# A change to a kernel

A Trainium2 kernel in Tile. Each change is traced through the code before it is run; then its result is given, and at the end why.

## The inputs

From the reference program:

~~~python
kernel_name = 'mk_pixart_seq_d2_seqx_r4_bf32a9'
~~~

The reference program's inputs, by name, type and shape:

~~~text
x: float32 [8, 512, 256]
cond_1024: float32 [8, 256]
ctx_768: float32 [8, 64, 192]
L0_xcond_adaln_w: float32 [2304, 256]
L0_xcond_adaln_b: float32 [2304]
L0_xcond_qn_w: float32 [16]
L0_xcond_qn_b: float32 [16]
L0_xcond_kn_w: float32 [16]
L0_xcond_kn_b: float32 [16]
L0_xcond_ca_in_w: float32 [768, 256]
L0_xcond_ca_in_b: float32 [768]
L0_xcond_ca_out_w: float32 [256, 256]
L0_xcond_ca_out_b: float32 [256]
L0_xcond_cond_w: float32 [256, 192]
L0_xcond_cond_b: float32 [256]
L0_xcond_w1: float32 [1024, 256]
L0_xcond_w3: float32 [1024, 256]
L0_xcond_w2: float32 [256, 1024]
L1_xcond_ln1_w: float32 [256]
L1_xcond_ln1_b: float32 [256]
L1_xcond_g1_w: float32 [256, 256]
L1_xcond_g1_b: float32 [256]
L1_xcond_b1_w: float32 [256, 256]
L1_xcond_b1_b: float32 [256]
L1_xcond_ln2_w: float32 [256]
L1_xcond_ln2_b: float32 [256]
L1_xcond_g2_w: float32 [256, 256]
L1_xcond_g2_b: float32 [256]
L1_xcond_b2_w: float32 [256, 256]
L1_xcond_b2_b: float32 [256]
L1_xcond_sa_wq: float32 [256, 1024]
L1_xcond_sa_wkv: float32 [256, 2048]
L1_xcond_sa_wo: float32 [1024, 256]
L1_xcond_sa_bo: float32 [256]
L1_xcond_ca_lnc_w: float32 [192]
L1_xcond_ca_lnc_b: float32 [192]
L1_xcond_ca_wq: float32 [256, 1024]
L1_xcond_ca_wkv: float32 [192, 2048]
L1_xcond_ca_wo: float32 [1024, 256]
L1_xcond_ca_bo: float32 [256]
L1_xcond_ff_w1: float32 [256, 1024]
L1_xcond_ff_b1: float32 [1024]
L1_xcond_ff_w2: float32 [1024, 256]
L1_xcond_ff_b2: float32 [256]
~~~

## The kernel

This version passes the check below. Parts that the changes do not touch are left out, as marked.

~~~python
from contextlib import ExitStack
import numpy as np
import concourse.bass as bass
import concourse.tile as tile
from concourse import mybir
from concourse.masks import make_identity
from concourse._compat import with_exitstack
F32 = mybir.dt.float32
I32 = mybir.dt.int32
AF = mybir.ActivationFunctionType
ALU = mybir.AluOpType
AX = mybir.AxisListType
ENG = mybir.EngineType
B, N, D, H, T, CD, FF = 8, 512, 256, 16, 64, 192, 1024
P = 128
NT = N // P
EPS0, EPS1 = 1e-6, 1e-5
HD0, HD1 = D // H, 64
DX = D + HD0
NPAIR = H // 2
_COLS = {}
_n = 0
for _name, _w in (("qw", 1), ("qb", 1), ("kw", 1), ("kb", 1), ("bq", 2), ("bk", 2), ("condb", 2),
                  ("ln1w", 2), ("ln1b", 2), ("ln2w", 2), ("ln2b", 2), ("lncw", 2), ("lncb", 2),
                  ("ffb1", 8), ("mask", 8), ("parity", 2)):
    _COLS[_name] = (_n, _n + _w)
    _n += _w
NCOL = _n
_ROWS = {n: (i * D, (i + 1) * D) for i, n in enumerate(("bv", "cab0", "sabo", "cabo", "ffb2"))}
SH_SA, SC_SA, G_SA, SH_CA, SC_CA, G_CA, SH_FF, SC_FF, G_FF = (i * D for i in range(9))
BOUND = 1e18
class Block:
    def __init__(self, scores, values):
        self.scores, self.values = scores, values
        self.before, self.after = [], []
def run_blocks(blocks, beside=None):
    beside = dict(beside or {})
    for fn in beside.pop(-1, []):
        fn()
    early, late = {}, {}
    for i, bl in enumerate(blocks):
        for lead, fn in bl.before:
            early.setdefault(max(i - lead, 0), []).append(fn)
        for lag, fn in bl.after:
            late.setdefault(i + 1 + lag, []).append(fn)
    i = 0
    while i <= len(blocks) or any(k >= i for k in (*late, *beside)):
        for fn in early.get(i, []):
            fn()
        if i < len(blocks):
            for fn in blocks[i].scores:
                fn()
        if 1 <= i <= len(blocks):
            for fn in blocks[i - 1].values:
                fn()
        for fn in (*late.get(i, []), *beside.get(i, [])):
            fn()
        i += 1
def fast_path(ctx: ExitStack, tc: tile.TileContext, a: dict, out: bass.AP):
    nc = tc.nc
    const = ctx.enter_context(tc.tile_pool(name="const", bufs=1))
    xpool = ctx.enter_context(tc.tile_pool(name="xpool", bufs=1))
    small = ctx.enter_context(tc.tile_pool(name="small", bufs=4))
    dram = ctx.enter_context(tc.tile_pool(name="dram", bufs=2, space=bass.MemoryType.DRAM))
    psum = ctx.enter_context(tc.tile_pool(name="psum", bufs=2, space=bass.MemoryType.PSUM))
# ... lines 66 to 71 left out
        return psum.tile([P, 512], F32, tag="D", name="ps_D", bufs=1)
    def bank_x():
        turns[0] += 1
        n = turns[0] % (2 + len(extra))
        if n < len(extra):
            return extra[n]()
        return psum.tile([P, 512], F32, tag="X", name="ps_X", bufs=2)
    extra.append(bank_d)
    def mm(o, lhsT, rhs, start=True, stop=True):
        nc.tensor.matmul(o, lhsT, rhs, start=start, stop=stop)
    ident = const.tile([P, P], F32, name="ident")
    make_identity(nc, ident)
    ones = const.tile([1, P], F32, name="ones")
    nc.gpsimd.memset(ones, 1.0)
    mhalf = const.tile([P, 64], F32, name="mhalf")
    nc.gpsimd.memset(mhalf, -0.5)
    cols = const.tile([P, NCOL], F32, name="cols")
# ... lines 89 to 91 left out
    chk = const.tile([P, 2, 128], F32, name="chk")
    nc.vector.memset(chk, 1.0)
# ... lines 94 to 97 left out
    def col(name):
        lo, hi = _COLS[name]
        return cols[:, lo:hi]
    def row(name):
        lo, hi = _ROWS[name]
        return rows[:, lo:hi]
    checks = [0]
    def check(src):
        c = checks[0]
        checks[0] += 1
        for i, op in enumerate((ALU.max, ALU.min)):
            nc.vector.tensor_reduce(chk[:, i, c : c + 1], src, AX.X, op)
    xs = [xpool.tile([P, NT, D], F32, name=f"x{b}") for b in range(B)]
    def load_x(b):
        nc.sync.dma_start(xs[b], a["x"][b].rearrange("(t p) d -> p t d", p=P))
    def load_w(name, place, p=P):
        w = wpool.tile([P, 2048], F32, tag=f"w{place}", name=f"w_{name}", bufs=1)
        k = a[name].shape[0] // p
# ... lines 116 to 127 left out
    def rstd_of(var, n, eps):
        r = small.tile([P, 64], F32, tag="rstd", name="rstd")
        nc.vector.tensor_scalar_add(r[:, :n], var, eps)
        nc.gpsimd.tensor_tensor(r[:, :n], r[:, :n], mhalf[:, :n], ALU.pow)
        return r
    def layernorm(dst, src, eps, parts=NT, width=D):
        st = small.tile([P, NT, 6], F32, tag="st", name="st")
        mv = small.tile([P, NT, 2], F32, tag="mv", name="mv")
        for t in range(parts):
            nc.vector.bn_stats(st[:, t, :], src[:, t, :])
            nc.vector.bn_aggr(mv[:, t, :], st[:, t, :])
        r = rstd_of(mv[:, :parts, 1], parts, eps)
        for t in range(parts):
            nc.vector.tensor_scalar(dst[:, t, :width], src[:, t, :], mv[:, t, 0:1], r[:, t : t + 1],
                                    ALU.subtract, ALU.mult)
    l0 = ctx.enter_context(ExitStack())
    keep0 = l0.enter_context(tc.tile_pool(name="keep0", bufs=1))
    modT = keep0.tile([P, 8, B], F32, name="modT")
    w_q0 = keep0.tile([P, 2, D], F32, name="w_q0")
    w_o0 = keep0.tile([P, 2, D], F32, name="w_o0")
    kb0 = keep0.tile([P, 2, B, 2, T], F32, name="kb0")
    vb0 = keep0.tile([P, B, NPAIR, 2, HD0], F32, name="vb0")
    qk_cols = keep0.tile([P, 2], F32, name="qk_cols")
    modd = dram.tile([B, 9 * D], F32, name="modd")
    sa0 = l0.enter_context(ExitStack())
    wk = sa0.enter_context(tc.tile_pool(name="sa0", bufs=2, side="right"))
    hs = [wk.tile([P, NT, H, 32], F32, name=f"h{i}", bufs=1) for i in range(2)]
# ... lines 155 to 245 stand in the diff
            mm(ps[:, :D], kvT[:, kc, t * P : (t + 1) * P], wv0[:, kc, :], kc == 0, kc == 1)
        pv = ps[:, :D].rearrange("p (h e d) -> p h e d", e=2, d=HD0)
        bv = row("bv").rearrange("p (h e d) -> p h e d", e=2, d=HD0)
        for i in range(2):
            r = slice(T * i, T * i + T)
# ... lines 251 to 261 stand in the diff
                                        ALU.add, ALU.mult)
                nc.vector.tensor_scalar(bm[:, k, :], gbT[:, lo + k, :], 1.0, col(wb)[:, k : k + 1],
                                        ALU.add, ALU.mult)
                nc.vector.tensor_tensor(bm[:, k, :], bm[:, k, :], gbT[:, lo + 2 + k, :], ALU.add)
    ctx_z = sp.tile([P, 4, CD], F32, name="ctx_z")
    def context1():
        for k in range(2):
            ps = bank_x()
            for t in range(4):
                nc.tensor.transpose(ps[:96, t * P : (t + 1) * P], ctx_z[:, t, k * 96 : (k + 1) * 96], ident)
            nc.vector.tensor_scalar(ctxzT[:, k, :], ps[:96, :], col("lncw")[:96, k : k + 1],
                                    col("lncb")[:96, k : k + 1], ALU.mult, ALU.add)
    def spread(dst, b, lo, n):
        nc.sync.dma_start(dst, modd[b : b + 1, lo : lo + n].to_broadcast([P, n]))
    def transposed(pool, z, b, am, bm, bufs=2):
        hT = pool.tile([P, 2, N], F32, tag="hT", name="hT", bufs=bufs)
        for k in range(2):
            ps = bank_x()
            for t in range(NT):
                nc.tensor.transpose(ps[:, t * P : (t + 1) * P], z[:, t, k * P : (k + 1) * P], ident)
            nc.scalar.activation(hT[:, k, :], ps, AF.Identity, bias=bm[:, k, b : b + 1], scale=am[:, k, b : b + 1])
        return hT
    def normed(pool, b, eps):
        z = pool.tile([P, NT, D], F32, tag="z", name="z", bufs=1)
        layernorm(z, xs[b], eps)
        return z
    def add_row(b, r):
        nc.gpsimd.tensor_tensor(xs[b], xs[b], r[:, None, :].to_broadcast([P, NT, D]), ALU.add)
# ... lines 290 to 293 left out
        ps = bank_x()
# ... lines 295 to 297 left out
    def add_to(b):
        def take(qp, ps):
            x = xs[b][:, 2 * qp : 2 * qp + 2, :]
            nc.vector.tensor_tensor(x, ps, x, ALU.add)
        return take
    def add_gated(pool, b, gate):
        def take(qp, ps):
            tmp = pool.tile([P, 2, D], F32, tag="tmp", name="tmp", bufs=1)
            nc.vector.tensor_tensor(tmp, ps, gate[:, None, :].to_broadcast([P, 2, D]), ALU.mult)
            x = xs[b][:, 2 * qp : 2 * qp + 2, :]
            nc.vector.tensor_tensor(x, x, tmp, ALU.add)
        return take
    def flat(d):
        v = d.rearrange({2: "h n -> (h n)", 3: "j e n -> (j e n)"}[len(d.shape)])
        return v.rearrange("(p i) -> p i", p=P)
    blocks = []
    beside = {}
    def at(i, fn):
        beside.setdefault(max(i, -1), []).append(fn)
    CYCLE = H + 2
    X0, X1 = 9, 13
# ... lines 319 to 367 stand in the diff
            lo = c * P + par * HD0
            for t in range(NT):
                nc.tensor.transpose(ps[:, t * P : (t + 1) * P], s["z"][:, t, lo : lo + P], ident)
            q = wk.tile([P, N], F32, tag="q", name="q", bufs=2)
            k = wk.tile([P, N], F32, tag="k", name="k", bufs=2)
            nc.scalar.activation(q, ps, AF.Identity, bias=qk_cols[:, 1:2], scale=qk_cols[:, 0:1])
            nc.vector.tensor_scalar(k, ps, col("kw"), col("kb"), ALU.mult, ALU.add)
            s[g] = (q, k)
        def block(g, kt):
            c, par = divmod(g, 2)
            pr = {}
            def score():
                q, k = s[g]
                pss = [bank_s() for _ in range(2)]
                for j in range(4):
                    r = slice(32 * j, 32 * j + HD0)
                    mm(pss[j // 2][:, j % 2, :], k[r, kt * P : (kt + 1) * P], q[r, :])
                for u in range(2):
                    pr[u] = wk.tile([P, 2, N], F32, tag="p", name="p", bufs=4)
                    nc.scalar.activation(pr[u], pss[u], AF.Exp, scale=HD0 ** -0.5)
            def value():
                if kt == 0:
                    s["o", g] = bank_o()
                for j in range(4):
                    mm(s["o", g][32 * j : 32 * j + 32, :], s["h"][:, kt, 8 * c + 2 * j + par, :], pr[j // 2][:, j % 2, :],
# ... lines 393 to 398 left out
        def group_back(g):
            c, par = divmod(g, 2)
# ... lines 401 to 403 left out
            for t in range(NT):
                nc.tensor.transpose(ps[:, t * P : (t + 1) * P], s["oT", g][:, t * P : (t + 1) * P], ident)
            o = s["attn"][:, :, c * P : (c + 1) * P].rearrange("p t (j e d) -> p t j e d", j=4, e=2)[:, :, :, par, :]
            i = ps.rearrange("p (t j e) -> p t j e", t=NT, j=4)
            inv = small.tile([P, NT, 4], F32, tag="inv", name="inv")
            den = small.tile([P, NT, 4], F32, tag="den", name="den")
            nc.vector.tensor_copy(den, i[:, :, :, HD0])
            nc.vector.reciprocal(inv, den)
            nc.vector.tensor_tensor(o, i[:, :, :, 0:HD0], inv[:, :, :, None].to_broadcast([P, NT, 4, HD0]), ALU.mult)
            check(inv.rearrange("p t j -> p (t j)"))
            if g == 3:
                at_, x = s["attn"], xs[b]
                gate = s["bc"][:, None, 2 * D : 3 * D].to_broadcast([P, NT, D])
                nc.gpsimd.tensor_tensor(at_, at_, gate, ALU.mult)
                nc.gpsimd.tensor_tensor(x, x, at_, ALU.add)
        n = 0
        for g in range(4):
            for kt in range(NT):
                while n in (X0, X1):
                    n += 1
                i = base + n
# ... lines 425 to 441 stand in the diff
                            at(i - 4, lambda c=c: head_scale(c))
                if kt == 0:
                    at(i - 2, lambda g=g: queries_keys(g))
                if kt == NT - 1:
                    at(i + 1, lambda g=g: group_end(g))
                    at(i + 2, lambda g=g: group_back(g))
                n += 1
    def batch2(b):
        s = {}
        base = CYCLE * (b + 1)
        def prepare():
            s["gate"] = gate = wk2.tile([P, D], F32, tag="gate", name="gate", bufs=3)
            spread(gate, b, G_CA, D)
            s["z"] = normed(wk2, b, EPS0)
            gb = wk2.tile([P, D], F32, tag="gb", name="gb", bufs=1)
            nc.gpsimd.tensor_tensor(gb, gate, row("cab0"), ALU.mult)
            add_row(b, gb)
        def turn():
            s["hT"] = transposed(wk2, s["z"], b, modT[:, 2:4, :], modT[:, 0:2, :])
        def queries(c):
# ... lines 462 to 465 left out
            nc.vector.tensor_scalar_add(q, ps, col("bq")[:, c : c + 1])
        def block(c):
            def score():
                pss = [bank_s() for _ in range(2)]
                for j in range(4):
                    r = slice(32 * j, 32 * j + 32)
                    mm(pss[j // 2][:, j % 2, :], kb0[r, c, b, :, :].rearrange("p e t -> p (e t)"), s[c][r, :])
                for u in range(2):
                    s["p", c, u] = p = wk.tile([P, 2, N], F32, tag="p", name="p", bufs=4)
                    nc.scalar.activation(p, pss[u], AF.Exp, scale=HD0 ** -0.5)
            def value():
                o = bank_x()
                for j in range(4):
                    mm(o[32 * j : 32 * j + 32, :], vb0[:, b, 4 * c + j, :, :].rearrange("p e d -> p (e d)"),
# ... lines 480 to 493 left out
        def inverse(c):
# ... lines 495 to 500 left out
            nc.sync.dma_start(rb, rd.rearrange("j e n -> (j e) n")[:, None, :].to_broadcast([8, HD0, N]))
# ... lines 502 to 507 left out
        for c, n in enumerate((X0, X1)):
            blocks[base + n] = block(c)
            at(base + n + 3, lambda c=c: inverse(c))
            at(base + n + 5, lambda c=c: scaled(c))
        for qp in range(2):
            at(base + CYCLE + 1 + qp, lambda qp=qp: project_out(qp, lambda k: s["oT", k], w_o0, 2,
                                                            add_gated(wk2, b, s["gate"])))
    def batch3(b):
        s = {}
        base = CYCLE * (b + 2) + (3 if b in (B - 3, B - 2) else 0)
        def prepare():
            s["gate"] = gate = wk3.tile([P, D], F32, tag="gate3", name="gate3")
            spread(gate, b, G_FF, D)
            s["z"] = normed(wk2, b, EPS0)
        def turn():
            s["hT"] = transposed(wk2, s["z"], b, modT[:, 6:8, :], modT[:, 4:6, :])
        def up(f):
            if f == 0:
                s["hid"] = wk3.tile([P, 8, N], F32, tag="hid", name="hid", bufs=1)
            fs = slice(f * P, (f + 1) * P)
# ... lines 528 to 534 left out
            nc.scalar.activation(t, pss[0], AF.Tanh, scale=0.5)
            nc.vector.scalar_tensor_tensor(t, t, 1.0, pss[0], ALU.add, ALU.mult)
            nc.vector.tensor_tensor(s["hid"][:, f, :], pss[1], t, ALU.mult)
        def down(t):
            qp, j = divmod(t, 2)
            if j == 0:
                s["ps"] = bank_x()
            project_tile(s["ps"], j, lambda k: s["hid"][:, k, :], w_2, 8, t)
            if j == 1:
                add_gated(wk2, b, s["gate"])(qp, s["ps"].rearrange("p (j d) -> p j d", j=2))
        at(base + 5, prepare)
        at(base + 7, turn)
        for f in range(8):
            at(base + 8 + f, lambda f=f: up(f))
        for t in range(4):
            at(base + 16 + t, lambda t=t: down(t))
    blocks = [Block([], []) for _ in range(CYCLE * (B + 2))]
# ... lines 552 to 565 stand in the diff
        t1 = wk.tile([P, N], F32, tag="t1", name="t1")
        t2 = wk.tile([P, N], F32, tag="t2", name="t2")
        t1, t2 = (t[:, :].rearrange("p (j n) -> p j n", n=shape[-1]) for t in (t1, t2))
        nc.vector.tensor_tensor(t1, ps, c.to_broadcast(shape), ALU.mult)
        for i in range(2):
            src, d = slice(64 * i, 64 * i + 64), slice(64 - 64 * i, 128 - 64 * i)
            nc.vector.tensor_tensor(t2[d], ps[src], sn[src].to_broadcast([64, *shape[1:]]), ALU.mult)
        nc.gpsimd.tensor_tensor(dst, t1, t2, ALU.add)
    kv1_stack = ExitStack()
    kv1 = {}
    def open_keys1():
        kv1["pool"] = pool = kv1_stack.enter_context(tc.tile_pool(name="kv1", bufs=2))
        kv1["w"] = w = pool.tile([96, 2, H * HD1], F32, name="w_ck", bufs=1)
        load_k(w, a["ca_wk2"], 96)
        for n in ("rope_c", "rope_s2"):
            kv1[n] = t = pool.tile([P, T], F32, name=f"t_{n}", bufs=1)
            nc.sync.dma_start(t, a[n][:, 0:T])
    def keys1(p):
# ... lines 584 to 593 stand in the diff
        nonlocal wk2
        sp_stack.close()
        wk2 = l0.enter_context(tc.tile_pool(name="ca0", bufs=2))
        open_keys1()
    def open_ff():
        nonlocal wk3, w_1, w_3, w_2
        kv1_stack.close()
        wk3 = l0.enter_context(tc.tile_pool(name="ff0", bufs=2))
        w_1, w_3, w_2 = (wk3.tile([P, k, n // k], F32, tag=name, name=name, bufs=1)
                         for name, k, n in (("w_1", 2, 2048), ("w_3", 2, 2048), ("w_2", 8, 2048)))
        for w, name in ((w_1, "w1T"), (w_3, "w3T"), (w_2, "w2T")):
            load_k(w, a[name])
    def open_block1():
        nonlocal wpool, nk, rope_c, rope_s, w_sq, w_sk, w_sv, w_so
        sa0.close()
        wpool = ctx.enter_context(tc.tile_pool(name="wpool", bufs=5, side="right"))
        nk = ctx.enter_context(tc.tile_pool(name="nk", bufs=1, side="right"))
        rope_c, rope_s = load_table("rope_c", "c"), load_table("rope_s4", "s")
        w_sq = load_w("sa_wq4", 0)
        w_sk = load_w("sa_wk4", 1)
        w_sv = load_w("sa_wv", 2)
        w_so = load_w("sa_wo", 3)
    def first_norm():
        nonlocal ready
        ready = normed(nk, 0, EPS1)
        add_row(0, row("sabo"))
    def first_turn():
        nonlocal ready
        ready = transposed(nk, ready, 0, a1, b1, 1)
# ... lines 623 to 637 stand in the diff
    kvs = []
    def kv_first():
        w = wpool.tile([P, 2, NPAIR, 2, T], F32, tag="w4", name="kv", bufs=1)
        kvs.append((w[:, 0], w[:, 1]))
        return kvs[0]
    def load_kb(b):
        for i in range(4):
            r = slice(32 * i, 32 * i + 32)
            nc.sync.dma_start(kvs[b % 2][0][r, :, i % 2, :], k_d[r, :, b, :])
    def load_vb(b):
        for e in range(2):
            r = slice(64 * e, 64 * e + 64)
# ... lines 650 to 654 left out
        ps = bank_x()
# ... lines 656 to 660 left out
    with tc.tile_pool(name="ph4", bufs=2) as wk:
        NG = H // 4
# ... lines 663 to 665 left out
        def last(slot, fn):
            steps.setdefault(slot, []).append(fn)
        def batch4(b):
            s = {}
            base = 2 * NG * b
            def rows_():
                s["z"] = normed(nk, b, EPS1)
# ... lines 673 to 675 left out
            def values(half, ts):
                if ts[0] == 0:
                    s["v", half] = wk.tile([P, NT, 512], F32, tag="v", name="v")
                for t in ts:
                    ps = bank_x()
                    for k in range(2):
                        mm(ps, s["hT"][:, k, t * P : (t + 1) * P], w_sv[:, k, half * 512 : (half + 1) * 512],
                           k == 0, k == 1)
                    nc.scalar.copy(s["v", half][:, t, :], ps)
            def turned(g, w, tag, pss=None):
                even, odd = pss or (bank_x(), bank_x())
                for e, ps in enumerate((even, odd)):
# ... lines 688 to 694 left out
                nc.gpsimd.tensor_tensor(r[0], ec, os, ALU.subtract)
# ... lines 696 to 700 left out
            def score(g, kt):
                pss = [bank_s() for _ in range(2)]
                for e in range(2):
                    for j in range(4):
                        r = slice(32 * j, 32 * j + 32)
                        mm(pss[j // 2][:, j % 2, :], s["k", g][e][r, kt * P : (kt + 1) * P], s["q", g][e][r, :],
                           e == 0, e == 1)
                for u in range(2):
                    s["p", g, kt, u] = pr = wk.tile([P, 2, N], F32, tag="p", name="p", bufs=6)
                    nc.scalar.activation(pr, pss[u], AF.Exp, scale=HD1 ** -0.5)
# ... lines 711 to 754 left out
            def inverse_back(g):
                d = s["inv", g]
                for u in range(2):
                    s["rb", g, u] = rb = wk.tile([P, N], F32, tag="rb", name="rb", bufs=3)
                    for e in range(2):
                        queue(g).dma_start(rb[64 * e : 64 * e + 64, :],
                                           d[2 * u + e : 2 * u + e + 1, :].to_broadcast([64, N]))
            def scaled(g, engines=None):
                for u, eng in enumerate(engines or [nc.gpsimd] * 2):
                    o = s["oT", 2 * g + u]
                    eng.tensor_tensor(o, o, s["rb", g, u], ALU.mult)
            def out_tiles(qp):
                project_out(qp, lambda k: s["oT", k], w_so, 8, add_to(b))
            if b:
                last(base - 5, rows_)
                last(base - 3, turn)
                last(base - 3, lambda: queries(0))
                last(base - 2, lambda: values(0, (0, 1)))
                last(base - 2, lambda: keys(0))
# ... lines 774 to 832 left out
        with tc.manual_schedule(engines={ENG.PE, ENG.DVE, ENG.Activation, ENG.Pool}):
# ... lines 834 to 836 left out
    with tc.tile_pool(name="ph5", bufs=2) as wk:
        w_f1 = load_w("ff_w1", 1)
        w_f2 = load_w("ff_w2", 3)
        kvs.append(tuple(wk.tile([P, NPAIR, 2, T], F32, name=n, bufs=1) for n in ("kb", "vb")))
        turned_rows = {0: ready}
        def rows_(i):
# ... lines 843 to 877 left out
        def sums(b, half):
# ... lines 879 to 888 left out
            s["rec", half] = rec = wk.tile([P, 8 * N // P], F32, tag="rec", name="rec")
# ... lines 890 to 911 left out
            project_tile(s["ps"], t % 2, lhsT, w, 8, t)
# ... lines 913 to 1005 left out
        with tc.manual_schedule(engines={ENG.PE, ENG.DVE, ENG.Activation, ENG.Pool}):
# ... lines 1007 to 1011 left out
        self.before, self.after = [], []
# ... lines 1013 to 1034 left out
def general_path(ctx: ExitStack, tc: tile.TileContext, a: dict, out: bass.AP):
    nc = tc.nc
    const = ctx.enter_context(tc.tile_pool(name="const", bufs=1))
    xpool = ctx.enter_context(tc.tile_pool(name="xpool", bufs=1))
    wpool = ctx.enter_context(tc.tile_pool(name="wpool", bufs=7))
    small = ctx.enter_context(tc.tile_pool(name="small", bufs=4))
# ... lines 1041 to 1049 left out
    def bank_x():
        return bank("X", 2)
    def mm(o, lhsT, rhs, start=True, stop=True):
        nc.tensor.matmul(o, lhsT, rhs, start=start, stop=stop)
    ident = const.tile([P, P], F32, name="ident")
# ... lines 1055 to 1057 left out
    ones = const.tile([1, P], F32, name="ones")
    nc.gpsimd.memset(ones, 1.0)
    cols = const.tile([P, NCOL], F32, name="cols")
# ... lines 1061 to 1065 left out
    def col(name):
        lo, hi = _COLS[name]
        return cols[:, lo:hi]
    def row(name):
        lo, hi = _ROWS[name]
        return rows[:, lo:hi]
    xs = [xpool.tile([P, NT, D], F32, name=f"x{b}") for b in range(B)]
    def load_x(b):
        nc.sync.dma_start(xs[b], a["x"][b].rearrange("(t p) d -> p t d", p=P))
# ... lines 1075 to 1090 left out
    def layernorm(dst, src, eps, parts=NT, width=D):
        st = small.tile([P, NT, 6], F32, tag="st", name="st")
        mv = small.tile([P, NT, 2], F32, tag="mv", name="mv")
        for t in range(parts):
            nc.vector.bn_stats(st[:, t, :], src[:, t, :])
            nc.vector.bn_aggr(mv[:, t, :], st[:, t, :])
        r = rstd_of(mv[:, :parts, 1], parts, eps)
        for t in range(parts):
            nc.vector.tensor_scalar(dst[:, t, :width], src[:, t, :], mv[:, t, 0:1], r[:, t : t + 1],
                                    ALU.subtract, ALU.mult)
    l0 = ctx.enter_context(ExitStack())
    keep0 = l0.enter_context(tc.tile_pool(name="keep0", bufs=1))
    selb = keep0.tile([B, B, P], F32, name="selb")
    mod = keep0.tile([B, 9 * D], F32, name="mod")
    modT = keep0.tile([P, 8, B], F32, name="modT")
    kvT = keep0.tile([P, 2, B * T], F32, name="kvT")
    kT0 = keep0.tile([P, 2, B * T], F32, name="kT0")
    wv0 = keep0.tile([P, 2, D], F32, name="wv0")
    with tc.tile_pool(name="setup", bufs=1) as sp:
        cT = sp.tile([P, 2, B], F32, name="cT")
# ... lines 1111 to 1113 left out
        adaw = sp.tile([P, 2, 9 * D], F32, name="adaw")
        for lo, hi in ((0, 3 * D), (3 * D, 9 * D)):
            nc.sync.dma_start(adaw[:, :, lo:hi], a["adaln_wT"][:, lo:hi].rearrange("(k p) f -> p k f", p=P))
        load_x(0)
        ctx_in = sp.tile([P, 4, CD], F32, name="ctx_in")
        nc.sync.dma_start(ctx_in, a["ctx"].rearrange("(t p) d -> p t d", p=P))
        ctxT = sp.tile([96, 2, B * T], F32, name="ctxT")
        nc.sync.dma_start(ctxT, a["ctxT"].rearrange("(k p) t -> p k t", p=96))
        condw = sp.tile([96, 2, D], F32, name="condw")
        nc.sync.dma_start(condw, a["cond_wT"].rearrange("(k p) f -> p k f", p=96))
        wk0 = sp.tile([P, 2, D], F32, name="wk0")
# ... lines 1125 to 1128 left out
        gbw = sp.tile([P, 2, 4 * D], F32, name="gbw")
# ... lines 1130 to 1135 left out
        scT = sp.tile([P, 2, B], F32, name="scT")
        nc.scalar.activation(scT, cT, AF.Silu)
        def linear_rows(dst, xT, w, bias, width):
            for lo in range(0, width, 512):
                n = min(512, width - lo)
                ps = bank_x()
                for kc in range(2):
                    mm(ps[:B, :n], xT[:, kc, :], w[:, kc, lo : lo + n], kc == 0, False)
                mm(ps[:B, :n], ones[:, :B], bias[:, lo : lo + n], False, True)
                nc.scalar.copy(dst[:, lo : lo + n], ps[:B, :n])
        def to_columns(dst, src, chunks):
            ps = bank_t()
            for i, lo in enumerate(chunks):
                nc.tensor.transpose(ps[:, i * B : (i + 1) * B], src[:, lo : lo + P], ident[:B, :B])
            nc.vector.tensor_copy(dst.rearrange("p c b -> p (c b)"), ps[:, : len(chunks) * B])
# ... lines 1151 to 1153 left out
        for lo in (2, 6):
# ... lines 1155 to 1159 left out
            nc.vector.tensor_scalar_add(kvT[:, m, :], ps, col("condb")[:, m : m + 1])
# ... lines 1161 to 1164 left out
            nc.vector.tensor_scalar_add(kT0[:, m, :], ps, col("bk")[:, m : m + 1])
        gb = sp.tile([B, 4 * D], F32, name="gb")
        linear_rows(gb, cT, gbw, gbb, 4 * D)
        gbT = sp.tile([P, 8, B], F32, name="gbT")
        to_columns(gbT, gb, [k * P for k in range(8)])
        for (am, bm, lo, w, wb) in ((a1, b1, 0, "ln1w", "ln1b"), (a2, b2, 4, "ln2w", "ln2b")):
# ... lines 1171 to 1176 left out
        ctx_z = sp.tile([P, 4, CD], F32, name="ctx_z")
# ... lines 1178 to 1190 left out
    def spread(dst, b, lo, n):
        ps = bank_x()
        mm(ps[:, :n], selb[:, b, :], mod[:, lo : lo + n])
        nc.scalar.copy(dst, ps[:, :n])
    def softmax_rows(ps, p, den):
        nm = small.tile([P, 1], F32, tag="nm", name="nm")
        nc.vector.tensor_reduce(nm, ps, AX.X, ALU.max, negate=True)
        nc.scalar.activation(p, ps, AF.Exp, bias=nm, accum_out=den)
# ... lines 1199 to 1201 left out
        nc.vector.tensor_reduce(nm, sv, AX.X, ALU.max, negate=True)
# ... lines 1203 to 1209 left out
        ps = bank_t()
# ... lines 1211 to 1234 left out
    with tc.tile_pool(name="ph1", bufs=2) as wk:
        items = []
        def batch1(b):
            s = {}
            def norm():
                bc = wk.tile([P, 3 * D], F32, tag="bc", name="bc")
                spread(bc[:, 0 : 2 * D], b, SH_SA, 2 * D)
                spread(bc[:, 2 * D : 3 * D], b, G_SA, D)
                h = wk.tile([P, NT, DX], F32, tag="h", name="h")
                nc.gpsimd.memset(h[:, :, D:DX], 0.0)
                layernorm(h, xs[b], EPS0)
                hx = h[:, :, 0:D]
                nc.gpsimd.tensor_tensor(hx, hx, bc[:, None, D : 2 * D].to_broadcast([P, NT, D]), ALU.mult)
                nc.gpsimd.tensor_tensor(hx, hx, bc[:, None, 0:D].to_broadcast([P, NT, D]), ALU.add)
                z = wk.tile([P, NT, DX], F32, tag="zx", name="zx")
                nc.gpsimd.memset(z[:, :, D:DX], 0.0)
                hv = hx.rearrange("p t (h d) -> p t h d", d=HD0)
                zv = z[:, :, 0:D].rearrange("p t (h d) -> p t h d", d=HD0)
                mean = small.tile([P, NT, H], F32, tag="mean", name="mean", bufs=2)
                nc.vector.tensor_reduce(mean, hv, AX.X, ALU.add)
                nc.vector.tensor_scalar_mul(mean, mean, 1.0 / HD0)
                nc.vector.tensor_tensor(zv, hv, mean[:, :, :, None].to_broadcast([P, NT, H, HD0]), ALU.subtract)
                sq = wk.tile([P, NT, D], F32, tag="tok", name="sq")
                nc.scalar.activation(sq, z[:, :, 0:D], AF.Square)
                var = small.tile([P, NT, H], F32, tag="var", name="var", bufs=2)
                nc.vector.tensor_reduce(var, sq.rearrange("p t (h d) -> p t h d", d=HD0), AX.X, ALU.add)
                nc.vector.tensor_scalar_mul(var, var, 1.0 / HD0)
                r = rstd_of(var.rearrange("p t h -> p (t h)"), NT * H, EPS0)
                rv = r.rearrange("p (t h) -> p t h", t=NT)
                nc.vector.tensor_tensor(zv, zv, rv[:, :, :, None].to_broadcast([P, NT, H, HD0]), ALU.mult)
                s.update(bc=bc, h=h, z=z)
            def queries_keys(g):
                c, par = divmod(g, 2)
# ... lines 1268 to 1276 left out
            def head(g, j):
                c, par = divmod(g, 2)
                hd = 8 * c + 2 * j + par
# ... lines 1280 to 1313 left out
            def group_back(g):
                c, par = divmod(g, 2)
# ... lines 1316 to 1321 left out
                if g == 3:
                    at, x = s["attn"], xs[b]
                    gate = s["bc"][:, None, 2 * D : 3 * D].to_broadcast([P, NT, D])
# ... lines 1325 to 1336 left out
        qk_cols = keep0.tile([P, 2], F32, name="qk_cols")
# ... lines 1338 to 1344 left out
    with tc.tile_pool(name="ph2", bufs=2) as wk:
        items = []
        def batch2(b):
            s = {}
            def prepare():
                gate = wk.tile([P, D], F32, tag="gate", name="gate", bufs=3)
# ... lines 1351 to 1406 left out
                nc.vector.tensor_tensor(tmp, ps, s["gate"][:, None, :].to_broadcast([P, 2, D]), ALU.mult)
# ... lines 1408 to 1420 left out
    with tc.tile_pool(name="ph3", bufs=2) as wk:
        def prepare3(b):
            gate = wk.tile([P, D], F32, tag="gate", name="gate")
# ... lines 1424 to 1426 left out
        for b in range(B):
            gate, hT = ready
# ... lines 1429 to 1452 left out
    def rope(wk, ps, c, sn, shape, sums):
# ... lines 1454 to 1457 left out
        for i in range(4):
            src = slice(32 * i, 32 * i + 32)
# ... lines 1460 to 1463 left out
        ps = bank_x()
# ... lines 1465 to 1475 left out
    with tc.tile_pool(name="ph4", bufs=2) as wk:
        items = []
        def batch4(b):
            s = {}
            def norm():
                s["hT"] = normed_T(wk, xs[b], b, EPS1, a1, b1)
            def values(half, ts):
                if ts[0] == 0:
                    s["v", half] = wk.tile([P, NT, 512], F32, tag="v", name="v", bufs=3)
# ... lines 1485 to 1544 left out
    with tc.tile_pool(name="ph5", bufs=2) as wk:
        items = []
        def batch5(b):
            s = {}
            def norm():
                s["hT"] = normed_T(wk, xs[b], b, EPS1, a1, b1)
# ... lines 1551 to 1611 left out
    with tc.tile_pool(name="ph6", bufs=2) as wk:
# ... lines 1613 to 1635 left out
def _layout(inputs):
# ... lines 1637 to 1665 left out
    cols = np.zeros((P, NCOL), f)
    def put(name, v):
        lo, hi = _COLS[name]
# ... lines 1669 to 1704 left out
~~~

## The check

Each version is built for the chip and then run in the instruction-level simulator with its race detector on. The run must end, and the outputs must be finite and agree with the reference within bounds. A version can fail by a data race, a semaphore race, a deadlock, NaN or inf, wrong values, a read of memory that it has not written, or a refusal by the build. The simulator fills memory that was never written with NaN and refuses most reads of bytes that still belong to an earlier tile. Tile gives a tile its slot at its first write; tiles of one tag take their slots in the order in which the code first writes them, while other ready work may be reordered; a deadlock over slots is found when the kernel is built.

## Change 1, to the kernel above

~~~diff
--- before.py
+++ after.py
@@ -155,91 +155,110 @@
     sp_stack = ExitStack()
     sp = sp_stack.enter_context(tc.tile_pool(name="setup", bufs=1))
     cT = sp.tile([P, 2, B], F32, name="cT")
-    nc.sync.dma_start(cT, a["cT"].rearrange("(k p) b -> p k b", p=P))
-    mod = sp.tile([B, 9 * D], F32, name="mod")
-    nc.sync.dma_start(mod, a["adaln_b"].to_broadcast([B, 9 * D]))
     adaw = sp.tile([P, 2, 9 * D], F32, name="adaw")
-    def load_k(dst, src, p=P):
-        nc.sync.dma_start(dst, src.rearrange("(k p) f -> p k f", p=p))
-    load_k(adaw[:, :, 0 : 2 * D], a["adaln_wT"][:, 0 : 2 * D])
-    load_x(0)
-    nc.sync.dma_start(cols, a["cols"])
-    load_k(adaw[:, :, 2 * D : 3 * D], a["adaln_wT"][:, 2 * D : 3 * D])
-    load_k(adaw[:, :, 3 * D :], a["adaln_wT"][:, 3 * D :])
+    scT = sp.tile([P, 2, B], F32, name="scT")
+    sc32 = sp.tile([P, 2, 32], F32, name="sc32")
+    c32 = sp.tile([P, 2, 32], F32, name="c32")
+    sc0 = sp.tile([P, 2, P], F32, name="sc0")
+    mod = sp.tile([P, 768], F32, name="mod")
+    gb = sp.tile([P, D], F32, name="gb")
     ctxT = sp.tile([96, 2, B * T], F32, name="ctxT")
     condw = sp.tile([96, 2, D], F32, name="condw")
     wk0 = sp.tile([P, 2, D], F32, name="wk0")
     wv0 = sp.tile([P, 2, D], F32, name="wv0")
-    gb = sp.tile([B, 4 * D], F32, name="gb")
     gbw = sp.tile([P, 2, 4 * D], F32, name="gbw")
     ctx_in = sp.tile([P, 4, CD], F32, name="ctx_in")
+    def load_k(dst, src, p=P):
+        nc.sync.dma_start(dst, src.rearrange("(k p) f -> p k f", p=p))
     def load_rest():
         load_k(ctxT, a["ctxT"], 96)
         load_k(condw, a["cond_wT"], 96)
+        for j in range(4):
+            nc.sync.dma_start(gb[32 * j : 32 * j + B, :], a["gb_b"][:, D * j : D * j + D].to_broadcast([B, D]))
         nc.sync.dma_start(ctx_in, a["ctx"].rearrange("(t p) d -> p t d", p=P))
         load_k(wk0, a["wkT"])
+        load_x(1)
         load_k(wv0, a["wvT"])
         nc.sync.dma_start(rows, a["rows"].to_broadcast([P, 5 * D]))
-        nc.sync.dma_start(gb, a["gb_b"].to_broadcast([B, 4 * D]))
         load_k(gbw, a["gb_w"])
         load_k(w_q0, a["wqT"])
         load_k(w_o0, a["woT"])
-        for b in range(1, B):
+        for b in range(2, B):
             load_x(b)
-    scT = sp.tile([P, 2, B], F32, name="scT")
-    nc.scalar.activation(scT, cT, AF.Tanh, scale=0.5)
-    nc.vector.scalar_tensor_tensor(scT, scT, 1.0, cT, ALU.add, ALU.mult)
-    nc.vector.tensor_scalar_mul(scT, scT, 0.5)
-    def linear_rows(dst, xT, w, lo, n):
-        ps = bank_x()
-        for kc in range(2):
-            mm(ps[:B, :n], xT[:, kc, :], w[:, kc, lo : lo + n], kc == 0, kc == 1)
-        nc.vector.tensor_tensor(dst[:, lo : lo + n], ps[:B, :n], dst[:, lo : lo + n], ALU.add)
-    def to_columns(dst, src, chunks):
-        ps = bank_x()
-        for i, lo in enumerate(chunks):
-            nc.tensor.transpose(ps[:, i * B : (i + 1) * B], src[:, lo : lo + P], ident[:B, :B])
-        nc.vector.tensor_copy(dst.rearrange("p c b -> p (c b)"), ps[:, : len(chunks) * B])
     def awake(n):
         ps = bank_s()
         for _ in range(n):
             mm(ps[:, 0, 0:256], ident, chk.rearrange("p i c -> p (i c)"))
-    awake(4)
-    linear_rows(mod, scT, adaw, 0, 512)
-    nc.vector.tensor_scalar_add(mod[:, SC_SA : SC_SA + D], mod[:, SC_SA : SC_SA + D], 1.0)
     first_mod = bank_x()
-    mm(first_mod, ones, mod[0:1, 0 : 2 * D])
-    linear_rows(mod, scT, adaw, 512, 256)
-    nc.sync.dma_start(modd[:, 0 : 3 * D], mod[:, 0 : 3 * D])
-    awake(13)
-    for h in hs:
-        nc.gpsimd.memset(h, 0.0)
-        nc.gpsimd.memset(h[:, :, :, HD0 : HD0 + 1], 1.0)
-    nc.vector.tensor_copy(qk_cols, cols[:, 0:2])
+    ms = ExitStack()
+    ms.enter_context(tc.manual_schedule(engines={ENG.PE, ENG.DVE, ENG.Activation, ENG.Pool}))
+    nc.sync.dma_start(cT, a["cT"].rearrange("(k p) b -> p k b", p=P))
+    for k in range(2):
+        nc.scalar.dma_start(adaw[:, k, 0 : 2 * D], a["adaln_wT"][k * P : (k + 1) * P, 0 : 2 * D])
+    for t in range(NT):
+        nc.sync.dma_start(xs[0][:, t, :], a["x"][0][t * P : (t + 1) * P, :])
+    nc.vector.memset(mod, 0.0)
+    nc.vector.memset(gb, 0.0)
+    nc.gpsimd.memset(hs[0][:, :, :, HD0 + 1 : 32], 0.0)
+    nc.gpsimd.memset(hs[0][:, :, :, HD0 : HD0 + 1], 1.0)
+    nc.gpsimd.memset(sc32, 0.0)
+    nc.gpsimd.memset(c32, 0.0)
+    for j in range(4):
+        nc.sync.dma_start(mod[32 * j : 32 * j + B, 0 : 2 * D],
+                          a["adaln_b"][:, 2 * D * j : 2 * D * j + 2 * D].to_broadcast([B, 2 * D]))
+    nc.sync.dma_start(mod[0:B, 2 * D :], a["adaln_b"][:, 8 * D :].to_broadcast([B, D]))
+    nc.sync.dma_start(cols, a["cols"])
+    load_k(adaw[:, :, 2 * D :], a["adaln_wT"][:, 2 * D :])
+    nc.scalar.activation(scT, cT, AF.Tanh, scale=0.5)
+    nc.vector.scalar_tensor_tensor(scT, scT, 1.0, cT, ALU.add, ALU.mult)
+    nc.vector.tensor_scalar_mul(scT, scT, 0.5)
+    nc.vector.tensor_copy(sc0, scT[:, :, 0:1].to_broadcast([P, 2, P]))
+    awake(6)
+    for k in range(2):
+        mm(first_mod, sc0[:, k, :], adaw[:, k, 0 : 2 * D], k == 0, False)
+    mm(first_mod, ones, mod[0:1, 0 : 2 * D], False, False)
+    mm(first_mod[:, D : 2 * D], ones, chk[0:1].rearrange("p i c -> p (i c)"), False, True)
+    awake(16)
     def modulation():
-        for lo in range(3 * D, 9 * D, 512):
-            linear_rows(mod, scT, adaw, lo, 512)
-        nc.vector.tensor_scalar_mul(mod[:, G_FF : G_FF + D], mod[:, G_FF : G_FF + D], 0.5)
-        nc.sync.dma_start(modd[:, 3 * D :], mod[:, 3 * D :])
-        to_columns(modT, mod, [lo + k * P for lo in (SH_CA, SC_CA, SH_FF, SC_FF) for k in range(2)])
-        for lo in (2, 6):
-            nc.vector.tensor_scalar_add(modT[:, lo : lo + 2, :], modT[:, lo : lo + 2, :], 1.0)
+        nc.vector.tensor_copy(qk_cols, cols[:, 0:2])
+        ps = bank_x()
+        for k in range(2):
+            for j in range(4):
+                mm(ps[32 * j : 32 * j + 32, :], sc32[:, k, :], adaw[:, k, 2 * D * j : 2 * D * j + 2 * D], k == 0, k == 1)
+        nc.vector.tensor_tensor(mod[:, 0 : 2 * D], ps, mod[:, 0 : 2 * D], ALU.add)
+        nc.vector.tensor_scalar_add(mod[0:B, D : 2 * D], mod[0:B, D : 2 * D], 1.0)
+        for j in range(4):
+            nc.sync.dma_start(modd[:, 2 * D * j : 2 * D * j + 2 * D], mod[32 * j : 32 * j + B, 0 : 2 * D])
+    def modulation_end():
+        ps = bank_x()
+        for k in range(2):
+            mm(ps[:32, :D], sc32[:, k, :], adaw[:, k, 8 * D :], k == 0, k == 1)
+        last = mod[0:32, 2 * D :]
+        nc.vector.tensor_tensor(last, ps[:32, :D], last, ALU.add)
+        nc.vector.tensor_scalar_mul(last, last, 0.5)
+        nc.sync.dma_start(modd[:, 8 * D :], mod[0:B, 2 * D :])
+    def modulation_columns():
+        ps = bank_x()
+        for c in range(4):
+            nc.tensor.transpose(ps[:, c * P : (c + 1) * P], mod[:, c * P : (c + 1) * P], ident)
+        v = ps.rearrange("p (c j r) -> p c j r", c=4, j=4)
+        nc.vector.tensor_copy(modT[:, 0:2, :], v[:, 2:4, 1, 0:B])
+        nc.vector.tensor_scalar_add(modT[:, 2:4, :], v[:, 0:2, 2, 0:B], 1.0)
+        nc.vector.tensor_copy(modT[:, 4:6, :], v[:, 0:2, 3, 0:B])
+        nc.vector.tensor_scalar_add(modT[:, 6:8, :], v[:, 2:4, 3, 0:B], 1.0)
     kvT = sp.tile([P, 2, B * T], F32, name="kvT")
-    def context0():
-        nc.gpsimd.memset(vb0, 0.0)
-        for m in range(2):
-            ps = bank_x()
-            for kc in range(2):
-                mm(ps, condw[:, kc, m * P : (m + 1) * P], ctxT[:, kc, :], kc == 0, kc == 1)
-            nc.vector.tensor_scalar_add(kvT[:, m, :], ps, col("condb")[:, m : m + 1])
-    def keys0():
-        for m in range(2):
-            ps = bank_x()
-            for kc in range(2):
-                mm(ps, wk0[:, kc, m * P : (m + 1) * P], kvT[:, kc, :], kc == 0, kc == 1)
-            for e in range(2):
-                nc.vector.tensor_scalar(kb0[:, m, :, e, :], ps.rearrange("p (b t) -> p b t", b=B),
-                                        col("bk")[:, m : m + 1], col("parity")[:, e : e + 1], ALU.add, ALU.mult)
+    def context0(m):
+        ps = bank_x()
+        for kc in range(2):
+            mm(ps, condw[:, kc, m * P : (m + 1) * P], ctxT[:, kc, :], kc == 0, kc == 1)
+        nc.vector.tensor_scalar_add(kvT[:, m, :], ps, col("condb")[:, m : m + 1])
+    def keys0(m):
+        ps = bank_x()
+        for kc in range(2):
+            mm(ps, wk0[:, kc, m * P : (m + 1) * P], kvT[:, kc, :], kc == 0, kc == 1)
+        for e in range(2):
+            nc.vector.tensor_scalar(kb0[:, m, :, e, :], ps.rearrange("p (b t) -> p b t", b=B),
+                                    col("bk")[:, m : m + 1], col("parity")[:, e : e + 1], ALU.add, ALU.mult)
     def values0(t):
         ps = bank_x()
         for kc in range(2):
@@ -251,11 +270,20 @@
             for e in range(2):
                 nc.vector.tensor_tensor(vb0[T * e : T * e + T, 2 * t + i, :, e, :], pv[r, :, e, :], bv[r, :, e, :],
                                         ALU.add)
+    gbT = sp.tile([P, 8, B], F32, name="gbT")
     def modulation1():
-        for lo in range(0, 4 * D, 512):
-            linear_rows(gb, cT, gbw, lo, 512)
-        gbT = sp.tile([P, 8, B], F32, name="gbT")
-        to_columns(gbT, gb, [k * P for k in range(8)])
+        ps = bank_x()
+        for k in range(2):
+            for j in range(4):
+                mm(ps[32 * j : 32 * j + 32, :D], c32[:, k, :], gbw[:, k, D * j : D * j + D], k == 0, k == 1)
+        nc.vector.tensor_tensor(gb, ps[:, :D], gb, ALU.add)
+    def modulation1_columns():
+        ps = bank_x()
+        for k in range(2):
+            nc.tensor.transpose(ps[:, k * P : (k + 1) * P], gb[:, k * P : (k + 1) * P], ident)
+        nc.vector.tensor_copy(gbT.rearrange("p (j k) b -> p k j b", j=4),
+                              ps[:, :D].rearrange("p (k j r) -> p k j r", k=2, j=4)[:, :, :, 0:B])
+    def modulation1_end():
         for (am, bm, lo, w, wb) in ((a1, b1, 0, "ln1w", "ln1b"), (a2, b2, 4, "ln2w", "ln2b")):
             for k in range(2):
                 nc.vector.tensor_scalar(am[:, k, :], gbT[:, lo + k, :], 1.0, col(w)[:, k : k + 1],
@@ -319,49 +347,53 @@
     def batch1(b):
         s = {}
         base = CYCLE * b
-        def norm(half=None):
-            if not half:
-                s["bc"] = bc = wk.tile([P, 3 * D], F32, tag="bc", name="bc")
+        def parts(v, c, par):
+            hd = slice(8 * c, 8 * c + 8) if par is None else slice(8 * c + par, 8 * c + 8, 2)
+            return v.rearrange("p t (h d) -> p t h d", d=HD0)[:, :, hd]
+        def norm():
+            s["bc"] = bc = wk.tile([P, 3 * D], F32, tag="bc", name="bc")
+            s["h"] = hs[b % 2]
+            s["hv"] = s["h"][:, :, :, 0:HD0]
+            s["ln"] = ln = wk.tile([P, NT, D], F32, tag="ln", name="ln", bufs=1)
+            layernorm(ln, xs[b], EPS0)
+            if b:
                 spread(bc, b, SH_SA, 3 * D)
-                s["h"] = hs[b % 2]
-                s["hv"] = s["h"][:, :, :, 0:HD0]
-                s["ln"] = ln = wk.tile([P, NT, D], F32, tag="ln", name="ln", bufs=1)
-                layernorm(ln, xs[b], EPS0)
-            lo, n = (0, D) if half is None else (half * P, P)
-            eng, rows_ = (nc.gpsimd, s["bc"]) if b else (nc.vector, first_mod)
-            ln = s["ln"][:, :, lo : lo + n]
-            eng.tensor_tensor(ln, ln, rows_[:, None, D + lo : D + lo + n].to_broadcast([P, NT, n]), ALU.mult)
-            lv = ln.rearrange("p t (h d) -> p t h d", d=HD0)
-            shift = rows_[:, lo : lo + n].rearrange("p (h d) -> p h d", d=HD0)
-            eng.tensor_tensor(s["hv"][:, :, lo // HD0 : (lo + n) // HD0], lv,
-                              shift[:, None].to_broadcast([P, NT, n // HD0, HD0]), ALU.add)
-        def head_centre(c):
-            if c == 0:
-                s["z"] = wk.tile([P, NT, DX], F32, tag="zx", name="zx", bufs=1)
-                nc.gpsimd.memset(s["z"][:, :, D:DX], 0.0)
-            hv = s["hv"][:, :, 8 * c : 8 * c + 8]
-            z = s["z"][:, :, c * P : (c + 1) * P]
-            zv = z.rearrange("p t (h d) -> p t h d", d=HD0)
-            sh = [P, NT, 8]
-            mean = small.tile(sh, F32, tag="mean", name="mean", bufs=2)
+                nc.gpsimd.tensor_tensor(ln, ln, bc[:, None, D : 2 * D].to_broadcast([P, NT, D]), ALU.mult)
+                shift = bc[:, 0:D].rearrange("p (h d) -> p h d", d=HD0)
+                nc.gpsimd.tensor_tensor(s["hv"], ln.rearrange("p t (h d) -> p t h d", d=HD0),
+                                        shift[:, None].to_broadcast([P, NT, H, HD0]), ALU.add)
+        def first_modulated(c, par=None):
+            lv = parts(s["ln"], c, par)
+            n = lv.shape[2]
+            hv = s["hv"][:, :, 8 * c : 8 * c + 8] if par is None else s["hv"][:, :, 8 * c + par : 8 * c + 8 : 2]
+            sh, sc = (parts(first_mod[:, None, i * D : (i + 1) * D], c, par).to_broadcast([P, NT, n, HD0])
+                      for i in range(2))
+            nc.vector.tensor_tensor(lv, lv, sc, ALU.mult)
+            nc.vector.tensor_tensor(hv, lv, sh, ALU.add)
+        def head_rows():
+            s["z"] = wk.tile([P, NT, DX], F32, tag="zx", name="zx", bufs=1)
+            nc.gpsimd.memset(s["z"][:, :, D:DX], 0.0)
+        def head_centre(c, par=None):
+            hv = s["hv"][:, :, 8 * c : 8 * c + 8] if par is None else s["hv"][:, :, 8 * c + par : 8 * c + 8 : 2]
+            sh = [P, NT, hv.shape[2]]
+            mean = small.tile(sh, F32, tag=f"mean{sh[2]}", name="mean", bufs=2)
             nc.vector.tensor_reduce(mean, hv, AX.X, ALU.add)
             nc.vector.tensor_scalar_mul(mean, mean, 1.0 / HD0)
-            nc.vector.tensor_tensor(zv, hv, mean[:, :, :, None].to_broadcast([*sh, HD0]), ALU.subtract)
-        def head_var(c):
-            sh = [P, NT, 8]
-            sq = s["ln"][:, :, c * P : (c + 1) * P]
-            nc.scalar.activation(sq, s["z"][:, :, c * P : (c + 1) * P], AF.Square)
-            s["var", c] = var = small.tile(sh, F32, tag="var", name="var", bufs=2)
-            nc.vector.tensor_reduce(var, sq.rearrange("p t (h d) -> p t h d", d=HD0), AX.X, ALU.add)
+            nc.vector.tensor_tensor(parts(s["z"][:, :, 0:D], c, par), hv,
+                                    mean[:, :, :, None].to_broadcast([*sh, HD0]), ALU.subtract)
+        def head_var(c, par=None):
+            sq, z = parts(s["ln"], c, par), parts(s["z"][:, :, 0:D], c, par)
+            sh = [P, NT, z.shape[2]]
+            nc.scalar.activation(sq, z, AF.Square)
+            s["var", c, par] = var = small.tile(sh, F32, tag=f"var{sh[2]}", name="var", bufs=2)
+            nc.vector.tensor_reduce(var, sq, AX.X, ALU.add)
             nc.vector.tensor_scalar(var, var, 1.0 / HD0, EPS0, ALU.mult, ALU.add)
-        def head_scale(c, par=None):
-            hd = slice(0, 8) if par is None else slice(par, 8, 2)
-            n = 8 if par is None else 4
-            zv = s["z"][:, :, c * P : (c + 1) * P].rearrange("p t (h d) -> p t h d", d=HD0)[:, :, hd]
-            r = small.tile([P, NT, n], F32, tag=f"rstd0{n}", name="rstd0", bufs=2)
+        def head_scale(c, par=None, eng=None):
+            var, z = s["var", c, par], parts(s["z"][:, :, 0:D], c, par)
+            n = z.shape[2]
             half = mhalf[:, 0 : NT * n].rearrange("p (t h) -> p t h", t=NT)
-            nc.gpsimd.tensor_tensor(r, s["var", c][:, :, hd], half, ALU.pow)
-            nc.gpsimd.tensor_tensor(zv, zv, r[:, :, :, None].to_broadcast([P, NT, n, HD0]), ALU.mult)
+            nc.gpsimd.tensor_tensor(var, var, half, ALU.pow)
+            (eng or nc.gpsimd).tensor_tensor(z, z, var[:, :, :, None].to_broadcast([P, NT, n, HD0]), ALU.mult)
         def queries_keys(g):
             c, par = divmod(g, 2)
             ps = bank_x()
@@ -425,17 +457,28 @@
                 blocks[i] = block(g, kt)
                 if g == 0 and kt == 0:
                     if b == 0:
-                        at(-1, lambda: norm(0))
-                        at(-1, lambda: head_centre(0))
-                        at(-1, lambda: head_var(0))
-                        at(-1, lambda: head_scale(0, 0))
-                        at(0, lambda: head_scale(0, 1))
-                        at(0, lambda: norm(1))
-                        at(0, lambda: head_centre(1))
-                        at(1, lambda: head_var(1))
-                        at(1, lambda: head_scale(1))
+                        def before():
+                            norm()
+                            head_rows()
+                            first_modulated(0, 0)
+                            head_centre(0, 0)
+                            head_var(0, 0)
+                            head_scale(0, 0, nc.vector)
+                        def gate():
+                            spread(s["bc"][:, 2 * D : 3 * D], b, G_SA, D)
+                        at(-1, before)
+                        at(0, lambda: first_modulated(0, 1))
+                        at(0, lambda: head_centre(0, 1))
+                        at(1, lambda: head_var(0, 1))
+                        at(1, lambda: head_scale(0, 1))
+                        at(2, lambda: first_modulated(1))
+                        at(3, lambda: head_centre(1))
+                        at(4, lambda: head_var(1))
+                        at(4, lambda: head_scale(1))
+                        at(6, gate)
                     else:
                         at(i - 10, norm)
+                        at(i - 6, head_rows)
                         for c in range(2):
                             at(i - 6, lambda c=c: head_centre(c))
                             at(i - 5, lambda c=c: head_var(c))
@@ -552,14 +595,26 @@
     for b in range(B):
         batch1(b)
     at(-1, load_rest)
+    at(0, lambda: nc.vector.tensor_copy(sc32[:, :, 0:B], scT))
     at(1, modulation)
-    at(3, context0)
-    at(5, keys0)
-    for t in range(4):
-        at(7 + t, lambda t=t: values0(t))
-    at(12, modulation1)
-    at(5, lambda: layernorm(ctx_z, ctx_in, EPS1, 4, CD))
-    at(14, context1)
+    at(3, modulation_columns)
+    at(3, modulation_end)
+    at(4, lambda: context0(0))
+    at(5, lambda: context0(1))
+    at(6, lambda: nc.gpsimd.memset(vb0, 0.0))
+    at(7, lambda: keys0(0))
+    at(8, lambda: keys0(1))
+    for h in hs[1:]:
+        at(5, lambda h=h: nc.gpsimd.memset(h[:, :, :, HD0 + 1 : 32], 0.0))
+        at(5, lambda h=h: nc.gpsimd.memset(h[:, :, :, HD0 : HD0 + 1], 1.0))
+    for t, i in enumerate((9, 9, 11, 12)):
+        at(i, lambda t=t: values0(t))
+    at(9, lambda: layernorm(ctx_z, ctx_in, EPS1, 4, CD))
+    at(12, lambda: nc.vector.tensor_copy(c32[:, :, 0:B], cT))
+    at(13, modulation1)
+    at(13, context1)
+    at(14, modulation1_columns)
+    at(15, modulation1_end)
     k_d = dram.tile([P, NPAIR, B, T], F32, name="k_d", bufs=1)
     v_d = dram.tile([P, NPAIR, B, T], F32, name="v_d", bufs=1)
     def rope_pair(wk, ps, c, sn, shape, dst):
@@ -584,10 +639,11 @@
         ps = bank_x()
         for k in range(2):
             mm(ps, kv1["w"][:, k, p * P : (p + 1) * P], ctxzT[:, k, :], k == 0, k == 1)
-        q = kv1["pool"].tile([P, N], F32, tag="q", name="q")
+        kv1[p] = q = kv1["pool"].tile([P, N], F32, tag="q", name="q", bufs=3)
         rope_pair(kv1["pool"], ps.rearrange("p (j n) -> p j n", j=B), kv1["rope_c"][:, None, :], kv1["rope_s2"][:, None, :],
                   [P, B, T], q.rearrange("p (j n) -> p j n", j=B))
-        nc.sync.dma_start(k_d[:, p], q.rearrange("p (b t) -> p b t", b=B))
+    def store_keys1(p):
+        nc.sync.dma_start(k_d[:, p], kv1[p].rearrange("p (b t) -> p b t", b=B))
     wk2 = wk3 = w_1 = w_3 = w_2 = None
     wpool = nk = rope_c = rope_s = w_sq = w_sk = w_sv = w_so = ready = None
     def open_cross():
@@ -623,15 +679,16 @@
     at(CYCLE, open_cross)
     for p in range(NPAIR):
         at(CYCLE + 2 + 2 * p, lambda p=p: keys1(p))
-    at(2 * CYCLE, open_ff)
+        at(CYCLE + 5 + 2 * p, lambda p=p: store_keys1(p))
+    at(2 * CYCLE + 2, open_ff)
     at(CYCLE * B + X1 + 3, open_block1)
     at(CYCLE * (B + 1) + 10, first_norm)
     at(CYCLE * (B + 1) + 12, first_turn)
     for b in range(B):
         batch2(b)
         batch3(b)
-    with tc.manual_schedule(engines={ENG.PE, ENG.DVE, ENG.Activation, ENG.Pool}):
-        run_blocks(blocks, beside)
+    run_blocks(blocks, beside)
+    ms.close()
     l0.close()
     extra.clear()
     cross = {}
~~~

### Trace

Step 1. The hunks, in order.
- Setup: `mod` becomes `[P, 768]` and `gb` becomes `[P, D]`, each with four row groups at partitions 32j. New tiles `sc32`, `c32`, `sc0`. `first_mod` is accumulated directly in a PSUM X bank. `manual_schedule` opens early as `ms`. `modulation` splits in three; `context0` and `keys0` take `m`.
- `modulation1` splits in three; `gbT` moves out.
- `batch1`: new `parts`, `first_modulated`, `head_rows`; `head_centre`, `head_var` and `head_scale` take a parity. Tags `mean{n}`, `var{n}`.
- Schedule of batch 0: a function `before` at -1, the rest at 0 to 6.
- Setup work moves among slots 0 to 15; the memsets of `hs[1]` go to 5.
- `keys1` keeps `q` with `bufs=3`; `store_keys1` comes 3 slots later.
- `open_ff` moves to `2 * CYCLE + 2`; `ms.close()` follows `run_blocks`.

Step 2. Is `first_mod` right? `sc0[:, k, :]` repeats `scT[:, k, 0]` over 128 columns, so two matmuls put batch 0's row on every partition. Then `mm(first_mod, ones, mod[0:1, 0 : 2 * D], False, False)` adds row 0 of the bias (K=1, N=512), and the last matmul adds `chk[0:1]`, 256 ones, to columns 256 to 511, the scale. Only k=0 has start, and nothing else starts in that bank in between, since `awake` takes `bank_s`. Columns 0 to 255 get no stop flag; the Trainium skill's PSUM page says that `last_mm` has no observable effect. The values are right.

Step 3. Can the X rotation deadlock on `first_mod`? Taking the hidden counter to start at zero with one extra bank, the calls give: `first_mod` X, `queries_keys(0)` X, `modulation` D, `queries_keys(1)` X again. The last reader of `first_mod` is `first_modulated(1)` at 2, appended while g=0, kt=0 is handled; `queries_keys(1)` at 4-2=2 is appended later. The reader precedes the third X tile in program order, so no cycle arises.

Step 4. Do the four row groups land where the readers look? In `modulation`, j covers adaLN columns 512j to 512j+511, at partitions 32j to 32j+31, with M=32 and legal starts 0, 32, 64, 96. Each start clears only its own quadrant of the bank, as the PSUM page has it, so the interleaved groups stand apart. `modd` gets 512j from rows 32j to 32j+7; `8 * D` comes from `modulation_end`. Columns: SH_CA = 768 is j=1, c=2,3, matching `v[:, 2:4, 1, 0:B]`; SC_CA = 1024 is j=2, c=0,1; SH_FF = 1536 is j=3, c=0,1; SC_FF = 1792 is j=3, c=2,3. All four match. The unused rows hold zeros by the memset of `mod` and of `sc32`.

Step 5. `modulation1`: j covers `gbw` columns 256j; the transposed `ps` has k, j, r, and `gbT` index 2j+k is (j k). That agrees with the former order k*P for 8 chunks. `c32` is zeroed by gpsimd and filled at 12, before 13. `gb` is zeroed, then filled by four DMAs in `load_rest`.

Step 6. `hs[0]`: columns 17 to 31 and 16 are set at the start, 0 to 15 by `first_modulated`. Blocks of g=0 read heads 0, 2, 4, 6, written at -1. g=1 first reads at block 4, heads 1, 3, 5, 7, written at 0. g=2 begins at 8, after slot 2. `hs[1]` is set at 5 and its `hv` by `norm` from slot 8. These reads are covered.

Step 7. Who writes `z` before its first read in batch 0? `before` runs `head_rows`, which allocates `s["z"]` with `bufs=1` and clears only `s["z"][:, :, D:DX]`, columns 256 to 271. Then `head_centre(0, 0)` writes `parts(s["z"][:, :, 0:D], c, par)` with `slice(8 * c + par, 8 * c + 8, 2)`, that is heads 0, 2, 4, 6: columns 0-15, 32-47, 64-79, 96-111. `head_var(0, 0)` and `head_scale(0, 0, nc.vector)` touch the same heads.

`queries_keys(0)` is placed by `at(i - 2, ...)` with i=0, clamped to -1, so it follows `before` in the same list. It takes lo=0 and issues `nc.tensor.transpose(ps[...], s["z"][:, t, lo : lo + P], ident)`, reading columns 0 to 127 for t=0 to 3. Columns 16-31, 48-63, 80-95 and 112-127 are odd heads.

Step 8. Could something have written those odd columns earlier? `head_centre(0, 1)` is their first writer and is at 0, behind -1; under `manual_schedule` PE, DVE and Pool follow that order. Even with reordering, a reader traced first would not wait for a later writer. The slot is the first use of `zx`; the printed lines show no earlier pool closed at that place. In the old code `head_centre(0)` wrote all eight heads of c=0 before `queries_keys(0)`, and only the scaling was split by parity. That coverage is lost, so four 16-column strips are read unwritten, certainly.

Step 9. The same at g=1: lo=16, columns 16 to 143, at slot 2. Columns 128-143 are head 8, first written by `head_centre(1)` at 3. That is a second unwritten read. g=2 at 6 has lo=128, by then written; g=3 reads to 271, covered by the memset. For b≥1, `head_centre(c)` writes all heads at i-6, before i-2.

Step 10. Does the content of the strips matter to the numbers? Transposed row m depends on column m alone, so rows 16-31 of each 32 become NaN, and `score` uses only `slice(32 * j, 32 * j + HD0)`. The outputs may thus stay free of NaN; yet the read of unwritten bytes occurs.

Step 11. Remaining: `q` of p is written at 2+2p and stored at 5+2p, while q of p+3 comes at 8+2p, so three slots suffice. The last store is at CYCLE+19 = 2·CYCLE+1, before `open_ff` at 2·CYCLE+2. `spread` of the gate at 6 follows the `modd` write at 1.

Step 12. The forecast: the first and certain fault is the transpose of `z` in `queries_keys(0)`, before any block, over odd-head columns not yet written; NaN on the way is its shadow, less likely as the named failure. A pass would need the checker to overlook strips that no score consumes.

Verdict before the run: it reads memory that it has not written, or goes out of bounds (chance of passing: 10 in 100).

### Result

The version read memory that it had not written, or went out of bounds.

~~~text
RuntimeError: Attempt to read data for sbuf tensor qk_cols_109 (id: 32) accessed memory that's uninitialized
~~~

## Trying a fix

The message names `qk_cols` (its suffix and id 32 are tool names), not `z`. `queries_keys(0)` is placed by `at(i - 2, ...)` with i=0, clamped to -1, and its activation takes `qk_cols[:, 0:1]` as scale and `qk_cols[:, 1:2]` as bias. The only printed writer in this path, `nc.vector.tensor_copy(qk_cols, cols[:, 0:2])`, was moved from the setup into `modulation`, at slot 1. The repair has to put that copy before the activation: the end of `before` precedes `queries_keys(0)` in slot -1, and `cols` is loaded earlier. The same slip stands at `z`: in batch 0, `queries_keys(0)` and `queries_keys(1)` transpose columns not yet written, as steps 7 to 9 count. Clearing all of batch 0's `z` in `head_rows` supplies them.

~~~diff
--- before.py
+++ after.py
@@ -221,5 +221,4 @@
     awake(16)
     def modulation():
-        nc.vector.tensor_copy(qk_cols, cols[:, 0:2])
         ps = bank_x()
         for k in range(2):
@@ -373,5 +372,5 @@
         def head_rows():
             s["z"] = wk.tile([P, NT, DX], F32, tag="zx", name="zx", bufs=1)
-            nc.gpsimd.memset(s["z"][:, :, D:DX], 0.0)
+            nc.gpsimd.memset(s["z"][:, :, (D if b else 0) : DX], 0.0)
         def head_centre(c, par=None):
             hv = s["hv"][:, :, 8 * c : 8 * c + 8] if par is None else s["hv"][:, :, 8 * c + par : 8 * c + 8 : 2]
@@ -465,4 +464,5 @@
                             head_var(0, 0)
                             head_scale(0, 0, nc.vector)
+                            nc.vector.tensor_copy(qk_cols, cols[:, 0:2])
                         def gate():
                             spread(s["bc"][:, 2 * D : 3 * D], b, G_SA, D)
~~~

The copy now precedes every reader, and the clear gives the early transposes defined bytes in rows that no score uses. The later head writes overwrite the zeros, with the dependency tracked on the same tile. No tile is added, so space is unchanged, and the copy waits only on the load of `cols`, which needs nothing from the blocks. The remaining risk is a fault hidden behind the first one, in the moved setup or in left-out lines. Chance of passing: 80 in 100.

The patched version passed the check.

The run confirms the order of copy and read; the patched version was not run on a chip. Both edits passed together, so neither the clearing of `z` nor its need is proven alone. The patch cures the fault. It gives up the late copy, and `head_centre(0, 0)` now waits for the wider clear. "the copy waits only on the load of `cols`" is false: VectorE's kept order puts it behind the multiply of `head_scale(0, 0, nc.vector)` too.

## Why change 1 failed

The rule that decides is the check's: a version can fail by a read of memory that it has not written, here the activation's read of `qk_cols`. The order comes from the code. A read traced with no earlier writer gets nothing to wait for, and a later copy only follows it. Before the change the copy stood in straight setup code, ahead of `run_blocks`.

A chip would be harmed too (not run): ScalarE would compute `scale * in + bias`, per the Trainium skill's ScalarE page, with leftover SBUF bytes, and all scores of batch 0's first group use that `q`.

The trace in hindsight. The kind of failure was forecast, but by a wrong cause: no step tested `qk_cols`, nor did step 1 list the moved copy.

Step 12, "the first and certain fault is the transpose of `z`", is false as to what is reported first: the reported read is of another operand of `queries_keys(0)`. Step 10, "The outputs may thus stay free of NaN", is false for this version: with scale and bias unwritten, every row of group 0's `q` is affected, including those that `score` reads.

Steps 7 to 9 count the strips of `z` correctly: they have no printed earlier writer. No run confirms them as a failure, and why they were not reported first stays open. The patched version clears all of `z` for b=0, so its pass does not settle it. Step 3's counter start was a guess.

To carry over. When setup code moves into slot functions, list each tile it writes and compare the write's place with the first reader's, by slot after clamping and by list order within one slot; here slot 1 against slot -1. Finding one unwritten operand should not end the check of the other operands in the same function.
